# A change to a kernel

A Trainium2 kernel in Tile for eight cores. Each change is traced through the code before it is run; then its result is given, and at the end why.

## The inputs

From the reference program:

~~~python
kernel_name = 'mk_cond_seq_d1_seqx_r2_fb68ff'
~~~

The reference program's inputs, by name, type and shape, before any split over the cores:

~~~text
x: bfloat16 [64, 128, 512]
cond_2048: bfloat16 [64, 1024]
L0_cond_ln_g: bfloat16 [512]
L0_cond_ln_b: bfloat16 [512]
L0_cond_ada_w: bfloat16 [1536, 1024]
L0_cond_ada_b: bfloat16 [1536]
L0_cond_in_proj_w: bfloat16 [2048, 512]
L0_cond_conv_w: bfloat16 [1024, 4]
L0_cond_conv_b: bfloat16 [1024]
L0_cond_x_proj_w: bfloat16 [96, 1024]
L0_cond_dt_proj_w: bfloat16 [1024, 64]
L0_cond_dt_proj_b: bfloat16 [1024]
L0_cond_A_log: bfloat16 [1024, 16]
L0_cond_D_param: bfloat16 [1024]
L0_cond_out_proj_w: bfloat16 [512, 1024]
~~~

## The kernel

This version passes the check below. Lines that stand in the diff are not repeated here, as marked.

~~~python
# ... lines 1 to 3 stand in the diff
BF = mybir.dt.bfloat16
F32 = mybir.dt.float32
AF = mybir.ActivationFunctionType
# ... lines 7 to 17 stand in the diff
    nc = tc.nc
# ... lines 19 to 32 stand in the diff
        ones1 = big("ones1", [1, 256])
        inT = big("inT", [128, 4, 2048])
        outT = big("outT", [128, 8, 512])
        xpT = big("xpT", [128, 8, 96])
        dtT = big("dtT", [65, 1024])
        convd = big("convd", [128, 8, 5, 128])
        convb = big("convb", [1, 1024])
        Arep = big("Arep", [128, 1024])
        Srep = big("Srep", [128, 512])
        Trep = big("Trep", [128, 512])
        Grep = big("Grep", [128, 512])
# ... lines 44 to 145 stand in the diff
            nc.vector.tensor_tensor(Srep[:], sc1[:], lgr[:], ALU.mult)
# ... lines 147 to 334 stand in the diff
~~~

## The check

Each version is built for the chip and then run in the instruction-level simulator with its race detector on. The run must end, and the outputs must be finite and agree with the reference within bounds. A version can fail by a data race, a semaphore race, a deadlock, NaN or inf, wrong values, a read of memory that it has not written, or a refusal by the build. The simulator fills memory that was never written with NaN and refuses most reads of bytes that still belong to an earlier tile. Tile gives a tile its slot at its first write; tiles of one tag take their slots in the order in which the code first writes them, while other ready work may be reordered; a deadlock over slots is found when the kernel is built.

## Change 1, to the kernel above

~~~diff
--- before.py
+++ after.py
@@ -1,3 +1,4 @@
+from contextlib import ExitStack
 from concourse import mybir, bass
 from concourse.libnrt import PhysicalAddress, logical_to_physical_core_id, get_dma_mask_from_physical
 import concourse.tile as tile
@@ -7,11 +8,12 @@
 ALU = mybir.AluOpType
 ET = mybir.EngineType
 PSUM = bass.MemoryType.PSUM
+AX = mybir.AxisListType
+TS = 16
 TD = 32
 NCH = 128 // TD
-TS = 16
-SUBS = TD // TS
 TA = 4
+ND = 320
 def input_shard_spec():
     return {"x": (("core_a", "core_b", "hbm"), None, None), "cond_2048": (("core_a", "core_b", "hbm"), None)}
 def kernel(tc, ins, outs):
@@ -19,14 +21,16 @@
     out = outs[0]
     P = {k[len("L0_cond_"):]: v for k, v in ins.items() if k.startswith("L0_cond_")}
     x, cond = ins["x"], ins["cond_2048"]
-    pid = nc.partition_id()
-    recv = nc.dram_tensor("recv", [8, 128, 8 * 512], BF)
+    pid = nc.sync.partition_id()
+    recv = nc.dram_tensor("recv", [8, 8, 128, 512], BF)
     def dap(t, off, ap):
         return bass.AP(tensor=t, offset=off, ap=ap)
-    from contextlib import ExitStack
-    with ExitStack() as es:
+    es = ExitStack()
+    with es:
         cst = es.enter_context(tc.sbuf_pool(name="cst", bufs=1))
-        drp = es.enter_context(tc.tile_pool(name="drp", bufs=2, space=bass.MemoryType.DRAM))
+        wk = es.enter_context(tc.sbuf_pool(name="wk", bufs=2))
+        drp = es.enter_context(tc.tile_pool(name="drp", bufs=3, space=bass.MemoryType.DRAM))
+        pd = es.enter_context(tc.tile_pool(name="pd", bufs=2, space=PSUM))
         def big(name, shape, dt=BF):
             return cst.tile(shape, dt, name=name)
         ident = big("ident", [128, 128])
@@ -44,102 +48,91 @@
         msk = big("msk", [128, TS, 8, 16])
         sel = big("sel", [128, TS])
         bm = big("bm", [128, TS, 8])
-        obuf = big("obuf", [128, 8, 512])
+        bmt = big("bmt", [128, 8, 16])
         xall = big("xall", [128, 8, 512])
         mv = big("mv", [128, 8, 2], F32)
         rstd = big("rstd", [128, 8], F32)
-        for i in range(8):
-            nc.gpsimd.dma_start(out=xall[:, i], in_=x[:, i * TS:i * TS + TS, :])
-        for i in range(8):
-            st = cst.tile([128, 6], F32, name="st", bufs=2)
-            nc.vector.bn_stats(st[:], xall[:, i])
-            nc.vector.bn_aggr(mv[:, i], st[:])
-        nc.vector.tensor_scalar(rstd[:], mv[:, :, 1], 1e-5, None, ALU.add)
-        nc.scalar.activation(rstd[:], rstd[:], AF.Sqrt)
-        nc.vector.reciprocal(rstd[:], rstd[:])
-        with tc.sbuf_pool(name="ld", bufs=1) as ld, tc.tile_pool(name="pw", bufs=4, space=PSUM) as pw:
+        def pdt():
+            return pd.tile([128, 512], F32, name="pdt")
+        def pdb():
+            return pd.tile([128, 1024], BF, name="pdb", tag="pdt")
+        with tc.sbuf_pool(name="ld", bufs=1) as ld, tc.tile_pool(name="pw", bufs=2, space=PSUM) as pw:
             crep = ld.tile([128, 1024], BF, name="crep")
-            nc.sync.dma_start(out=crep[:], in_=dap(cond, 0, [[1024, 8], [0, 16], [1, 1024]]))
-            adan = ld.tile([128, 12, 1024], BF, name="adan")
-            nc.sync.dma_start(out=adan[:], in_=P["ada_w"][:, :].rearrange("(o p) d -> p o d", p=128))
-            inn = ld.tile([128, 16, 512], BF, name="inn")
-            nc.scalar.dma_start(out=inn[:], in_=P["in_proj_w"][:, :].rearrange("(o p) d -> p o d", p=128))
-            outn = ld.tile([128, 4, 1024], BF, name="outn")
-            nc.scalar.dma_start(out=outn[:], in_=P["out_proj_w"][:, :].rearrange("(o p) d -> p o d", p=128))
-            xpn = ld.tile([96, 1024], BF, name="xpn")
-            nc.sync.dma_start(out=xpn[:], in_=P["x_proj_w"][:, :])
-            dtn = ld.tile([128, 8, 64], BF, name="dtn")
-            nc.sync.dma_start(out=dtn[:], in_=P["dt_proj_w"][:, :].rearrange("(o p) d -> p o d", p=128))
-            nc.sync.dma_start(out=dtT[64:65, :], in_=P["dt_proj_b"][:].unsqueeze(0))
-            nc.sync.dma_start(out=convb[:], in_=P["conv_b"][:].unsqueeze(0))
-            coef = ld.tile([128, 8, 5], BF, name="coef")
-            nc.sync.dma_start(out=coef[:, :, 0:4], in_=P["conv_w"][:, :].rearrange("(o p) k -> p o k", p=128))
-            nc.sync.dma_start(out=coef[:, :, 4:5], in_=P["D_param"][:].rearrange("(o p) -> p o", p=128).unsqueeze(2))
-            alog = ld.tile([128, 8, 16], BF, name="alog")
-            nc.sync.dma_start(out=alog[:], in_=P["A_log"][:, :].rearrange("(o p) k -> p o k", p=128))
+            nc.scalar.dma_start(out=crep[:], in_=dap(cond, 0, [[1024, 8], [0, 16], [1, 1024]]))
+            adaT = ld.tile([128, 8, 1536], BF, name="adaT")
+            for k in range(8):
+                nc.sync.dma_start_transpose(out=adaT[:, k], in_=P["ada_w"][:, 128 * k:128 * k + 128])
+            for i in range(8):
+                nc.gpsimd.dma_start(out=xall[:, i], in_=x[:, i * TS:i * TS + TS, :])
+            for k in range(4):
+                nc.sync.dma_start_transpose(out=inT[:, k], in_=P["in_proj_w"][:, 128 * k:128 * k + 128])
             adab = ld.tile([1, 1536], BF, name="adab")
-            nc.sync.dma_start(out=adab[:], in_=P["ada_b"][:].unsqueeze(0))
+            nc.scalar.dma_start(out=adab[:], in_=P["ada_b"][:].unsqueeze(0))
             lgr = ld.tile([128, 512], BF, name="lgr")
             lbr = ld.tile([128, 512], BF, name="lbr")
-            nc.sync.dma_start(out=lgr[:], in_=dap(P["ln_g"], 0, [[0, 128], [1, 512]]))
-            nc.sync.dma_start(out=lbr[:], in_=dap(P["ln_b"], 0, [[0, 128], [1, 512]]))
+            nc.scalar.dma_start(out=lgr[:], in_=dap(P["ln_g"], 0, [[0, 128], [1, 512]]))
+            nc.scalar.dma_start(out=lbr[:], in_=dap(P["ln_b"], 0, [[0, 128], [1, 512]]))
+            coef = ld.tile([128, 8, 5], BF, name="coef")
+            nc.scalar.dma_start(out=coef[:, :, 0:4], in_=P["conv_w"][:, :].rearrange("(o p) k -> p o k", p=128))
+            nc.scalar.dma_start(out=coef[:, :, 4:5], in_=P["D_param"][:].rearrange("(o p) -> p o", p=128).unsqueeze(2))
+            nc.scalar.dma_start(out=convb[:], in_=P["conv_b"][:].unsqueeze(0))
+            dtn = ld.tile([128, 8, 64], BF, name="dtn")
+            nc.scalar.dma_start(out=dtn[:], in_=P["dt_proj_w"][:, :].rearrange("(o p) d -> p o d", p=128))
+            nc.scalar.dma_start(out=dtT[64:65, :], in_=P["dt_proj_b"][:].unsqueeze(0))
+            alog = ld.tile([128, 8, 16], BF, name="alog")
+            nc.scalar.dma_start(out=alog[:], in_=P["A_log"][:, :].rearrange("(o p) k -> p o k", p=128))
+            xpn = ld.tile([96, 1024], BF, name="xpn")
+            nc.scalar.dma_start(out=xpn[:], in_=P["x_proj_w"][:, :])
+            for k in range(8):
+                nc.sync.dma_start_transpose(out=outT[:, k], in_=P["out_proj_w"][:, 128 * k:128 * k + 128])
             nc.gpsimd.memset(ident[:], 1.0)
             nc.gpsimd.affine_select(out=ident[:], in_=ident[:], compare_op=ALU.is_equal, fill=0.0, base=0,
                                     pattern=[[-1, 128]], channel_multiplier=1)
             nc.gpsimd.memset(ones1[:], 1.0)
+            for m in range(8):
+                for k in range(5):
+                    eng = nc.vector if (m * 5 + k) % 3 else nc.gpsimd
+                    eng.tensor_tensor(convd[:, m, k], ident[:], coef[:, m, k:k + 1].broadcast_to([128, 128]), ALU.mult)
             nc.gpsimd.memset(msk[:], 1.0)
             nc.gpsimd.affine_select(out=msk[:], in_=msk[:], compare_op=ALU.is_equal, fill=0.0, base=0,
                                     pattern=[[-1, TS], [-16, 8], [0, 16]], channel_multiplier=1)
             self_ = ld.tile([128, TS], F32, name="self_")
-            nc.vector.tensor_reduce(self_[:], msk[:, :, :, 0], mybir.AxisListType.X, ALU.add)
+            nc.vector.tensor_reduce(self_[:], msk[:, :, :, 0], AX.X, ALU.add)
             nc.vector.tensor_copy(sel[:], self_[:])
-            nc.gpsimd.memset(bm[:], 1.0)
-            nc.gpsimd.affine_select(out=bm[:], in_=bm[:], compare_op=ALU.is_ge, fill=0.0, base=0,
-                                    pattern=[[0, TS], [-16, 8]], channel_multiplier=1)
-            nc.gpsimd.affine_select(out=bm[:], in_=bm[:], compare_op=ALU.is_ge, fill=0.0, base=15,
-                                    pattern=[[0, TS], [16, 8]], channel_multiplier=-1)
-            nc.gpsimd.tensor_tensor(convd[:].rearrange("p m k j -> p (m k) j"),
-                                    ident[:].unsqueeze(1).broadcast_to([128, 40, 128]),
-                                    coef[:].rearrange("p m k -> p (m k)").unsqueeze(2).broadcast_to([128, 40, 128]),
-                                    ALU.mult)
-            ev = [0]
-            def evac(o, i):
-                ev[0] += 1
-                if ev[0] % 2:
-                    nc.vector.tensor_copy(o, i)
-                else:
-                    nc.scalar.copy(o, i)
-            def transposes(dst, blocks, rows=128):
+            for m_, pat in ((bm, [0, TS, 8]), (bmt, [8, 0, 16])):
+                p1 = [[0, TS], [-16, 8]] if m_ is bm else [[-16, 8], [0, 16]]
+                p2 = [[0, TS], [16, 8]] if m_ is bm else [[16, 8], [0, 16]]
+                nc.gpsimd.memset(m_[:], 1.0)
+                nc.gpsimd.affine_select(out=m_[:], in_=m_[:], compare_op=ALU.is_ge, fill=0.0, base=0,
+                                        pattern=p1, channel_multiplier=1)
+                nc.gpsimd.affine_select(out=m_[:], in_=m_[:], compare_op=ALU.is_ge, fill=0.0, base=15,
+                                        pattern=p2, channel_multiplier=-1)
+            def transposes(eng, dst, blocks, rows=128):
                 pt = pw.tile([128, 8, 128], BF, name="pt")
                 w = blocks[0].shape[0]
                 for i, b in enumerate(blocks):
                     nc.tensor.transpose(pt[0:rows, i, 0:w], b, ident[0:w, 0:w])
-                evac(dst, pt[0:rows, 0:len(blocks), 0:w])
-            aexp = ld.tile([128, 8, 16], BF, name="aexp")
-            aexf = ld.tile([128, 8, 16], F32, name="aexf")
-            nc.scalar.activation(aexf[:], alog[:], AF.Exp)
-            nc.vector.tensor_scalar(aexp[:], aexf[:], -1.0, None, ALU.mult)
-            ar = ld.tile([128, 8, 8, 16], BF, name="ar")
-            nc.vector.tensor_copy(ar[:], aexp[:].unsqueeze(2).broadcast_to([128, 8, 8, 16]))
-            transposes(Arep[:].rearrange("p (m d) -> p m d", m=8), [ar[:, m].rearrange("p b n -> p (b n)") for m in range(8)])
-            for k in range(4):
-                for h in range(2):
-                    transposes(inT[:, k, 1024 * h:1024 * h + 1024].rearrange("p (m d) -> p m d", m=8),
-                               [inn[:, 8 * h + m, 128 * k:128 * k + 128] for m in range(8)])
+                if eng is nc.vector:
+                    eng.tensor_copy(dst, pt[0:rows, 0:len(blocks), 0:w])
+                else:
+                    eng.copy(dst, pt[0:rows, 0:len(blocks), 0:w])
             csil = ld.tile([128, 1024], BF, name="csil")
             nc.scalar.activation(csil[:], crep[:], AF.Silu)
             cT = ld.tile([128, 8, 128], BF, name="cT")
-            transposes(cT[:], [csil[:, 128 * k:128 * k + 128] for k in range(8)])
-            adaT = ld.tile([128, 8, 12, 128], BF, name="adaT")
+            transposes(nc.vector, cT[:], [csil[:, 128 * k:128 * k + 128] for k in range(8)])
+            pa = pw.tile([128, 3, 512], F32, name="pa", bufs=1)
             for k in range(8):
-                transposes(adaT[:, k, 0:8], [adan[:, o, 128 * k:128 * k + 128] for o in range(8)])
-                transposes(adaT[:, k, 8:12], [adan[:, o, 128 * k:128 * k + 128] for o in range(8, 12)])
-            pa = pw.tile([128, 3, 512], F32, name="pa", bufs=1)
-            for j in range(3):
-                for k in range(8):
-                    nc.tensor.matmul(pa[:, j], cT[:, k], adaT[:, k, 4 * j:4 * j + 4].rearrange("p a b -> p (a b)"),
-                                     start=k == 0, stop=False)
+                for j in (1, 0, 2):
+                    nc.tensor.matmul(pa[:, j], cT[:, k], adaT[:, k, 512 * j:512 * j + 512], start=k == 0, stop=False)
+            for j in (1, 0, 2):
                 nc.tensor.matmul(pa[:, j], ones1[:, 0:128], adab[:, 512 * j:512 * j + 512], start=False, stop=True)
+            for i in range(8):
+                st = cst.tile([128, 6], F32, name="st", bufs=2)
+                nc.vector.bn_stats(st[:], xall[:, i])
+                nc.vector.bn_aggr(mv[:, i], st[:])
+            nc.vector.tensor_scalar(rstd[:], mv[:, :, 1], 1e-5, None, ALU.add)
+            nc.scalar.activation(rstd[:], rstd[:], AF.Sqrt)
+            nc.vector.reciprocal(rstd[:], rstd[:])
             sc1 = ld.tile([128, 512], F32, name="sc1")
             tmp = ld.tile([128, 512], F32, name="tmp")
             nc.vector.tensor_scalar(sc1[:], pa[:, 1], 1.0, None, ALU.add)
@@ -147,188 +140,291 @@
             nc.vector.tensor_tensor(tmp[:], sc1[:], lbr[:], ALU.mult)
             nc.vector.tensor_tensor(Trep[:], tmp[:], pa[:, 0], ALU.add)
             nc.scalar.copy(Grep[:], pa[:, 2])
-            transposes(xpT[:], [xpn[:, 128 * k:128 * k + 128] for k in range(8)])
-            transposes(dtT[0:64, :].rearrange("p (m d) -> p m d", m=8), [dtn[:, m] for m in range(8)], rows=64)
-            for k in range(8):
-                transposes(outT[:, k].rearrange("p (m d) -> p m d", m=4),
-                           [outn[:, m, 128 * k:128 * k + 128] for m in range(4)])
-        wk = es.enter_context(tc.sbuf_pool(name="wk", bufs=2))
-        ap_ = es.enter_context(tc.sbuf_pool(name="ap", bufs=5))
-        gp = es.enter_context(tc.sbuf_pool(name="gp", bufs=6))
-        pd = es.enter_context(tc.tile_pool(name="pd", bufs=2, space=PSUM))
-        ph = es.enter_context(tc.tile_pool(name="ph", bufs=2, space=PSUM))
-        py = es.enter_context(tc.tile_pool(name="py", bufs=1, space=PSUM))
-        def pdt():
-            return pd.tile([128, 512], F32, name="pdt")
-        def pdb():
-            return pd.tile([128, 1024], BF, name="pdb", tag="pdt")
+            transposes(nc.scalar, xpT[:], [xpn[:, 128 * k:128 * k + 128] for k in range(8)])
+            transposes(nc.scalar, dtT[0:64, :].rearrange("p (m d) -> p m d", m=8), [dtn[:, m] for m in range(8)], rows=64)
+            aexp = ld.tile([128, 8, 16], BF, name="aexp")
+            aexf = ld.tile([128, 8, 16], F32, name="aexf")
+            nc.scalar.activation(aexf[:], alog[:], AF.Exp)
+            nc.vector.tensor_scalar(aexp[:], aexf[:], -1.0, None, ALU.mult)
+            ar = ld.tile([128, 8, 8, 16], BF, name="ar")
+            nc.vector.tensor_copy(ar[:], aexp[:].unsqueeze(2).broadcast_to([128, 8, 8, 16]))
+            transposes(nc.vector, Arep[:].rearrange("p (m d) -> p m d", m=8),
+                       [ar[:, m].rearrange("p b n -> p (b n)") for m in range(8)])
         xin_prev = [None]
+        blocks = {}
         def dense(c):
-            xnT = wk.tile([128, 4, 8, TD], BF, name="xnT")
-            xts = []
-            for s in range(SUBS):
-                t0 = c * TD + s * TS
-                i = c * SUBS + s
-                xt = xall[:, i]
-                xts.append(xt)
+            xhs = []
+            for s in range(2):
+                i = 2 * c + s
                 xh = wk.tile([128, 512], BF, name="xh")
-                nc.vector.tensor_scalar(xh[:], xt, mv[:, i, 0:1], rstd[:, i:i + 1], ALU.subtract, ALU.mult)
-                nc.gpsimd.tensor_tensor(xh[:], xh[:], Srep[:], ALU.mult)
-                nc.gpsimd.tensor_tensor(xh[:], xh[:], Trep[:], ALU.add)
-                pt = pdb()
+                nc.vector.tensor_scalar(xh[:], xall[:, i], mv[:, i, 0:1], rstd[:, i:i + 1], ALU.subtract, ALU.mult)
+                nc.vector.tensor_tensor(xh[:], xh[:], Srep[:], ALU.mult)
+                xhs.append(xh)
+                yield
+            xnT = wk.tile([128, 4, 2, 128], BF, name="xnT")
+            for s in range(2):
+                pt = pdt()
                 for k in range(4):
-                    nc.tensor.transpose(pt[:, 128 * k:128 * k + 128], xh[:, 128 * k:128 * k + 128], ident[:])
-                nc.scalar.copy(xnT[:, :, :, s * TS:s * TS + TS],
-                               pt[:, 0:512].rearrange("p (k b t) -> p k b t", k=4, b=8))
-            xin = wk.tile([128, 8, 8, TD + 3], BF, name="xin")
-            sz = wk.tile([128, 8, 8, TD], BF, name="sz")
-            u = wk.tile([128, 8, 8, TD], BF, name="u")
+                    ks = slice(128 * k, 128 * k + 128)
+                    nc.tensor.matmul(pt[:, ks], xhs[s][:, ks], ident[:], start=k == 0, stop=False, skip_group_check=True)
+                    nc.tensor.matmul(pt[:, ks], Trep[:, ks], ident[:], start=False, stop=k == 3, skip_group_check=True)
+                nc.scalar.copy(xnT[:, :, s], pt[:].rearrange("p (k t) -> p k t", k=4))
+                yield
+            xin = wk.tile([128, 8, 2, 8, TS + 3], BF, name="xin")
+            sz = wk.tile([128, 8, 2, 128], BF, name="sz", bufs=3)
+            u = wk.tile([128, 8, 2, 128], BF, name="u")
             if c == 0:
-                nc.gpsimd.memset(xin[:, :, :, 0:3], 0.0)
+                nc.gpsimd.memset(xin[:, :, 0, :, 0:3], 0.0)
             else:
-                nc.gpsimd.tensor_copy(xin[:, :, :, 0:3], xin_prev[0][:, :, :, TD:TD + 3])
+                nc.gpsimd.tensor_copy(xin[:, :, 0, :, 0:3], xin_prev[0][:, :, 1, :, TS:TS + 3])
             xin_prev[0] = xin
-            NT = 8 * TD
-            G = 512 // NT
-            for m in range(0, 16, G):
+            for m in range(0, 16, 2):
                 pp = pdt()
-                for g in range(G):
+                for g in range(2):
                     for k in range(4):
-                        nc.tensor.matmul(pp[:, g * NT:g * NT + NT], inT[:, k, 128 * (m + g):128 * (m + g) + 128],
-                                         xnT[:, k].rearrange("p b t -> p (b t)"), start=k == 0, stop=k == 3)
-                pv = pp[:].rearrange("p (g b t) -> p g b t", g=G, b=8)
+                        nc.tensor.matmul(pp[:, g * 256:g * 256 + 256], inT[:, k, 128 * (m + g):128 * (m + g) + 128],
+                                         xnT[:, k].rearrange("p s t -> p (s t)"), start=k == 0, stop=k == 3)
+                    if g == 0:
+                        yield
                 if m < 8:
-                    nc.vector.tensor_copy(xin[:, m:m + G, :, 3:3 + TD], pv)
+                    nc.scalar.copy(xin[:, m:m + 2, :, :, 3:3 + TS].rearrange("p g s b t -> p g (s b) t"),
+                                   pp[:].rearrange("p (g q t) -> p g q t", g=2, t=TS))
                 else:
-                    nc.scalar.activation(sz[:, m - 8:m - 8 + G], pv, AF.Silu)
-            for m in range(0, 8, G):
+                    nc.scalar.activation(sz[:, m - 8:m - 6], pp[:].rearrange("p (g s t) -> p g s t", g=2, s=2), AF.Silu)
+                if m == 6:
+                    nc.gpsimd.tensor_copy(xin[:, :, 1, :, 0:3], xin[:, :, 0, :, TS:TS + 3])
+                yield
+            for m in range(0, 8, 2):
                 pp = pdt()
-                for g in range(G):
-                    o = pp[:, g * NT:g * NT + NT]
+                for g in range(2):
+                    o = pp[:, g * 256:g * 256 + 256]
                     for k in range(4):
-                        nc.tensor.matmul(o, convd[:, m + g, k], xin[:, m + g, :, k:k + TD], start=k == 0, stop=False)
-                    nc.tensor.matmul(o, convb[:, 128 * (m + g):128 * (m + g) + 128], ones1[:, 0:NT], start=False, stop=True)
-                nc.scalar.activation(u[:, m:m + G], pp[:].rearrange("p (g b t) -> p g b t", g=G, b=8), AF.Silu)
+                        nc.tensor.matmul(o, convd[:, m + g, k],
+                                         xin[:, m + g, :, :, k:k + TS].rearrange("p s b t -> p (s b) t"),
+                                         start=k == 0, stop=False)
+                    nc.tensor.matmul(o, convb[:, 128 * (m + g):128 * (m + g) + 128], ones1[:], start=False, stop=True)
+                    if g == 0:
+                        yield
+                nc.scalar.activation(u[:, m:m + 2], pp[:].rearrange("p (g s t) -> p g s t", g=2, s=2), AF.Silu)
+                yield
             pr = pdt()
             for k in range(8):
-                nc.tensor.matmul(pr[0:64, 0:NT], xpT[:, k, 0:64], u[:, k].rearrange("p b t -> p (b t)"),
+                nc.tensor.matmul(pr[0:64, 0:256], xpT[:, k, 0:64], u[:, k].rearrange("p s t -> p (s t)"),
                                  start=k == 0, stop=k == 7)
-            dr = wk.tile([65, 8, TD], BF, name="dr")
+            dr = wk.tile([65, 2, 128], BF, name="dr")
             nc.gpsimd.memset(dr[64:65], 1.0)
-            nc.scalar.copy(dr[0:64], pr[0:64, 0:NT].rearrange("p (b t) -> p b t", b=8))
-            res = []
-            for s in range(SUBS):
-                ts = slice(s * TS, s * TS + TS)
-                us = wk.tile([128, 8, 8, TS], BF, name="us")
-                nc.gpsimd.tensor_copy(us[:], u[:, :, :, ts])
-                drs = wk.tile([65, 8, TS], BF, name="drs")
-                nc.gpsimd.tensor_copy(drs[:], dr[:, :, ts])
+            nc.scalar.copy(dr[0:64], pr[0:64, 0:256].rearrange("p (s t) -> p s t", s=2))
+            yield
+            dts, dus = [], []
+            for s in range(2):
                 dt = wk.tile([128, 1024], BF, name="dt")
                 for j in range(2):
                     pp = pdt()
-                    nc.tensor.matmul(pp[:], drs[:].rearrange("p b t -> p (b t)"), dtT[:, 512 * j:512 * j + 512],
-                                     start=True, stop=True)
+                    nc.tensor.matmul(pp[:], dr[:, s], dtT[:, 512 * j:512 * j + 512], start=True, stop=True)
                     nc.scalar.activation(dt[:, 512 * j:512 * j + 512], pp[:], AF.Softplus)
                 scr = drp.tile([8, TS, 1024], BF, name="scr")
                 nc.sync.dma_start(out=scr[:, :, :].rearrange("b t d -> (b t) d"), in_=dt[:])
+                blocks[2 * c + s] = dict(scr=scr, sz=sz, u=u, s=s)
+                dts.append(dt)
+                yield
+            for s in range(2):
+                R = blocks[2 * c + s]
                 ut = pdb()
                 for m in range(8):
-                    nc.tensor.transpose(ut[:, 128 * m:128 * m + 128], us[:, m].rearrange("p b t -> p (b t)"), ident[:])
-                du = wk.tile([128, 1024], BF, name="du", bufs=2 * SUBS)
-                nc.vector.tensor_tensor(du[:], ut[:], dt[:], ALU.mult)
+                    nc.tensor.transpose(ut[:, 128 * m:128 * m + 128], u[:, m, s], ident[:])
+                du = wk.tile([128, 1024], BF, name="du", bufs=4)
+                nc.vector.tensor_tensor(du[:], ut[:], dts[s][:], ALU.mult)
+                R["du"] = du
+                yield
                 pb = pdt()
                 for k in range(8):
-                    nc.tensor.matmul(pb[:, 0:32], us[:, k].rearrange("p b t -> p (b t)"), xpT[:, k, 64:96],
-                                     start=k == 0, stop=k == 7)
+                    nc.tensor.matmul(pb[:, 0:32], u[:, k, s], xpT[:, k, 64:96], start=k == 0, stop=k == 7)
                 bc = wk.tile([128, 32], BF, name="bc")
-                nc.vector.tensor_copy(bc[:], pb[:, 0:32])
-                Bs = wk.tile([128, TS, 8, 16], BF, name="Bs")
-                nc.vector.tensor_tensor(Bs[:].rearrange("p t b n -> p (t b) n"), msk[:].rearrange("p t b n -> p (t b) n"),
-                                        bc[:, 0:16].unsqueeze(1).broadcast_to([128, 8 * TS, 16]), ALU.mult)
+                nc.scalar.copy(bc[:], pb[:, 0:32])
+                yield
+                Bs = wk.tile([128, TS, 8, 16], BF, name="Bs", bufs=3)
+                for h in range(2):
+                    hs = slice(8 * h, 8 * h + 8)
+                    nc.vector.tensor_tensor(Bs[:, hs].rearrange("p t b n -> p (t b) n"),
+                                            msk[:, hs].rearrange("p t b n -> p (t b) n"),
+                                            bc[:, 0:16].unsqueeze(1).broadcast_to([128, 64, 16]), ALU.mult)
+                    if h == 0:
+                        yield
+                R["Bs"] = Bs
                 Cm = wk.tile([128, 8, 16], BF, name="Cm")
-                nc.vector.tensor_tensor(Cm[:], bmt[:], bc[:, 16:32].unsqueeze(1).broadcast_to([128, 8, 16]), ALU.mult)
+                nc.gpsimd.tensor_tensor(Cm[:], bmt[:], bc[:, 16:32].unsqueeze(1).broadcast_to([128, 8, 16]), ALU.mult)
+                cb = wk.tile([128, 16], F32, name="cb")
+                cb1 = wk.tile([128, 1], F32, name="cb1")
+                nc.vector.tensor_tensor(cb[:], bc[:, 0:16], bc[:, 16:32], ALU.mult)
+                nc.vector.tensor_reduce(cb1[:], cb[:], AX.X, ALU.add)
+                dcb = wk.tile([128, 128], BF, name="dcb", bufs=3)
+                nc.gpsimd.tensor_scalar(dcb[:], ident[:], cb1[:], None, ALU.mult)
+                R["dcb"] = dcb
+                yield
                 pc = pdt()
                 nc.tensor.matmul(pc[:, 0:TS], Cm[:].rearrange("p b n -> p (b n)"), sel[:], start=True, stop=True)
                 cc_ = wk.tile([128, TS], BF, name="cc_")
-                nc.vector.tensor_copy(cc_[:], pc[:, 0:TS])
-                Cb = wk.tile([128, TS, 8], BF, name="Cb")
-                nc.vector.tensor_tensor(Cb[:], bm[:], cc_[:].unsqueeze(2).broadcast_to([128, TS, 8]), ALU.mult)
-                cb = wk.tile([128, 16], F32, name="cb")
-                cb1 = wk.tile([128, 1], F32, name="cb1")
-                nc.vector.tensor_tensor(cb[:], bc[:, 0:16], bc[:, 16:32], ALU.mult)
-                nc.vector.tensor_reduce(cb1[:], cb[:], mybir.AxisListType.X, ALU.add)
-                dcb = wk.tile([128, 128], BF, name="dcb")
-                nc.vector.tensor_scalar(dcb[:], ident[:], cb1[:], None, ALU.mult)
-                res.append(dict(scr=scr, us=us, du=du, Bs=Bs, Cb=Cb, dcb=dcb, xt=xts[s], sz=sz, ts=ts))
-            return res
-        bmt = big("bmt", [128, 8, 16])
-        nc.gpsimd.memset(bmt[:], 1.0)
-        nc.gpsimd.affine_select(out=bmt[:], in_=bmt[:], compare_op=ALU.is_ge, fill=0.0, base=0,
-                                pattern=[[-16, 8], [0, 16]], channel_multiplier=1)
-        nc.gpsimd.affine_select(out=bmt[:], in_=bmt[:], compare_op=ALU.is_ge, fill=0.0, base=15,
-                                pattern=[[16, 8], [0, 16]], channel_multiplier=-1)
-        Hprev = [None, None]
-        def block(i, R):
-            Y = py.tile([128, 8, 8, TS], F32, name="Y")
-            for m in range(8):
-                ym = Y[:, m].rearrange("p b t -> p (b t)")
-                nc.tensor.matmul(ym, convd[:, m, 4], R["us"][:, m].rearrange("p b t -> p (b t)"),
-                                 start=m % 4 == 0, stop=False, skip_group_check=True)
+                nc.scalar.copy(cc_[:], pc[:, 0:TS])
+                Cb = wk.tile([128, TS, 8], BF, name="Cb", bufs=3)
+                nc.gpsimd.tensor_tensor(Cb[:], bm[:], cc_[:].unsqueeze(2).broadcast_to([128, TS, 8]), ALU.mult)
+                R["Cb"] = Cb
+                yield
+        ap_ = es.enter_context(tc.sbuf_pool(name="ap", bufs=4))
+        gp = es.enter_context(tc.sbuf_pool(name="gp", bufs=6))
+        ph = es.enter_context(tc.tile_pool(name="ph", bufs=2, space=PSUM))
+        py = es.enter_context(tc.tile_pool(name="py", bufs=1, space=PSUM))
+        ats = {}
+        def decay_load(q):
+            i, r = divmod(q * TA, TS)
+            at = ap_.tile([128, TA, 1024], BF, name="at")
+            nc.sync.dma_start(out=at[:], in_=blocks[i]["scr"][:, r:r + TA, :].rearrange("b t d -> b (t d)")
+                              .unsqueeze(1).broadcast_to([8, 16, TA * 1024]))
+            ats[q] = at
+        def decay_mul(q, h):
+            at = ats[q]
+            r = slice(2 * h, 2 * h + 2)
+            nc.vector.tensor_tensor(at[:, r, 0:ND], at[:, r, 0:ND], Arep[:, 0:ND].unsqueeze(1).broadcast_to([128, 2, ND]), ALU.mult)
+            nc.gpsimd.tensor_tensor(at[:, r, ND:1024], at[:, r, ND:1024],
+                                    Arep[:, ND:1024].unsqueeze(1).broadcast_to([128, 2, 1024 - ND]), ALU.mult)
+        def decay_exp(q, r):
+            nc.scalar.activation(ats[q][:, r], ats[q][:, r], AF.Exp)
+        H = [None, None]
+        g = {}
+        Y = {}
+        ypend = []
+        yready = set()
+        def inject(t, j):
+            i, tl = divmod(t, TS)
+            R = blocks[i]
+            h = ph.tile([128, 512], F32, name="H%d" % j)
+            nc.tensor.matmul(h[:], R["Bs"][:, tl].rearrange("p b n -> p (b n)"), R["du"][:, 512 * j:512 * j + 512],
+                             start=True, stop=t == 0)
+            return h
+        def carry(t, j, h):
+            nc.tensor.matmul(h[:], ident[:], g[t][:, 512 * j:512 * j + 512], start=False, stop=True)
+        def ydiag(i, half):
+            R = blocks[i]
+            if half == 0:
+                Y[i] = py.tile([128, 8, 8, TS], F32, name="Y")
+            for m in range(4 * half, 4 * half + 4):
+                ym = Y[i][:, m].rearrange("p b t -> p (b t)")
+                nc.tensor.matmul(ym, convd[:, m, 4], R["u"][:, m, R["s"]], start=m % 4 == 0, stop=False, skip_group_check=True)
                 nc.tensor.matmul(ym, R["du"][:, 128 * m:128 * m + 128], R["dcb"][:], start=False, stop=False,
                                  skip_group_check=True)
-            at = None
-            for tl in range(TS):
-                t = i * TS + tl
-                if tl % TA == 0:
-                    at = ap_.tile([128, TA, 1024], BF, name="at")
-                    nc.sync.dma_start(out=at[:], in_=R["scr"][:, tl:tl + TA, :].rearrange("b t d -> b (t d)")
-                                      .unsqueeze(1).broadcast_to([8, 16, TA * 1024]))
-                    nv = 2
-                    for q in range(TA):
-                        eng = nc.vector if q < 2 else nc.gpsimd
-                        eng.tensor_tensor(at[:, q], at[:, q], Arep[:], ALU.mult)
-                    nc.scalar.activation(at[:], at[:], AF.Exp)
-                first = t == 0
-                g = None if first else gp.tile([128, 1024], BF, name="g")
-                for j in range(2):
-                    js = slice(512 * j, 512 * j + 512)
-                    H = ph.tile([128, 512], F32, name="H%d" % j)
-                    nc.tensor.matmul(H[:], R["Bs"][:, tl].rearrange("p b n -> p (b n)"), R["du"][:, js],
-                                     start=True, stop=first)
-                    if not first:
-                        nc.vector.tensor_tensor(g[:, js], Hprev[j][:], at[:, tl % TA, js], ALU.mult)
-                        nc.tensor.matmul(H[:], ident[:], g[:, js], start=False, stop=True)
-                    Hprev[j] = H
-                if not first:
-                    for m in range(8):
-                        nc.tensor.matmul(Y[:, m, :, tl], g[:, 128 * m:128 * m + 128], R["Cb"][:, tl],
-                                         start=False, stop=tl == TS - 1 and m % 4 == 3, skip_group_check=True)
-            yg = wk.tile([128, 8, 8, TS], BF, name="yg")
-            nc.vector.tensor_tensor(yg[:], Y[:], R["sz"][:, :, :, R["ts"]], ALU.mult)
+            if half:
+                yready.add(i)
+        def ystep(t):
+            i, tl = divmod(t, TS)
+            for m in range(8):
+                nc.tensor.matmul(Y[i][:, m, :, tl], g[t][:, 128 * m:128 * m + 128], blocks[i]["Cb"][:, tl],
+                                 start=False, stop=tl == TS - 1 and m % 4 == 3, skip_group_check=True)
+            del g[t]
+        def finish_block(i):
+            R = blocks[i]
+            yg = wk.tile([128, 8, 128], BF, name="yg")
+            for half in range(2):
+                ms = slice(4 * half, 4 * half + 4)
+                nc.vector.tensor_tensor(yg[:, ms], Y[i][:, ms].rearrange("p m b t -> p m (b t)"),
+                                        R["sz"][:, ms, R["s"]], ALU.mult)
+            yield
+            if i < 7:
+                ydiag(i + 1, 0)
+                yield
+                ydiag(i + 1, 1)
+                yield
             po = pdt()
             for k in range(8):
-                nc.tensor.matmul(po[:], yg[:, k].rearrange("p b t -> p (b t)"), outT[:, k], start=k == 0, stop=k == 7)
-            o1 = wk.tile([128, 512], F32, name="o1")
+                nc.tensor.matmul(po[:], yg[:, k], outT[:, k], start=k == 0, stop=k == 7)
+                if k == 3:
+                    yield
+            o1 = wk.tile([128, 512], BF, name="o1")
+            ob = wk.tile([128, 512], BF, name="ob", bufs=3)
             nc.vector.tensor_tensor(o1[:], po[:], Grep[:], ALU.mult)
-            nc.vector.tensor_tensor(obuf[:, i], o1[:], R["xt"], ALU.add)
-        for c in range(NCH):
-            rs = dense(c)
-            for s in range(SUBS):
-                block(c * SUBS + s, rs[s])
-        with tc.collective(replica_groups=[list(range(8))], shared_outs=[recv[:, :, :]], sems=1) as cc:
-            (sem,) = cc.sems
+            (nc.gpsimd if i < 7 else nc.vector).tensor_tensor(ob[:], o1[:], xall[:, i], ALU.add)
+            yield
+            nc.sync.dma_start(out=out[0:8, TS * i:TS * i + TS, :], in_=ob[:])
             for arm in tc.SwitchCoreId([ET.Pool], n=128):
                 r = arm.logical % 8
                 base = arm.logical - r
                 phys0 = logical_to_physical_core_id(base, arm.node_id_4)
                 pa0 = PhysicalAddress.from_phys(phys0, node_id=arm.node_id_4)
                 mask = get_dma_mask_from_physical(int(arm) % 128, phys0)
-                cc.remote_dma(recv[r], obuf[:].rearrange("p i e -> p (i e)"), remote_sem=sem, pid=pa0.pnc,
-                              routing_id=pa0.rid, dma_engine_mask=mask)
-                if r == 0:
-                    cc.wait_inc(sem, 96, acquire=[recv[:, :, :]])
-        with tc.If(pid == 0):
-            for r in range(8):
-                for b in range(8):
-                    nc.sync.dma_start(out=out[8 * r + b].rearrange("(i t) e -> t i e", t=TS),
-                                      in_=recv[r, 16 * b:16 * b + 16].rearrange("t (i e) -> t i e", i=8))
+                if r:
+                    cc.remote_dma(recv[i, r], ob[:], remote_sem=cc.sems[i], pid=pa0.pnc, routing_id=pa0.rid,
+                                  dma_engine_mask=mask)
+                else:
+                    if i == 0:
+                        cc.wait_entry_barrier(synchronizes=[])
+                    cc.wait_inc(cc.sems[i], 80, acquire=[recv[i]])
+            yield
+        def collect(i):
+            nc.sync.dma_start(out=out[8:64, TS * i:TS * i + TS, :],
+                              in_=recv[i, 1:8].rearrange("r (b t) e -> (r b) (t e)", b=8), cond=pid == 0)
+        for _ in dense(0):
+            pass
+        for q in range(3):
+            decay_load(q)
+        for q in range(2):
+            for h in range(2):
+                decay_mul(q, h)
+        for r in range(TA):
+            decay_exp(0, r)
+        ydiag(0, 0)
+        ydiag(0, 1)
+        NQ = 128 // TA
+        with tc.collective(replica_groups=[list(range(8))], shared_outs=[recv[:, :, :, :]], sems=8) as cc, \
+                tc.manual_schedule(engines={ET.PE, ET.Activation, ET.DVE, ET.Pool, ET.SP}):
+            den = dense(1)
+            fin = None
+            H = [inject(0, 0), inject(0, 1)]
+            for t in range(128):
+                i, tl = divmod(t, TS)
+                q, r = divmod(t, TA)
+                if t:
+                    g[t] = gp.tile([128, 1024], BF, name="g")
+                Hn = [None, None]
+                for j in range(2):
+                    js = slice(512 * j, 512 * j + 512)
+                    if t:
+                        nc.vector.tensor_tensor(g[t][:, js], H[j][:], ats[q][:, r, js], ALU.mult)
+                        carry(t, j, Hc[j])
+                    cur = Hc[j] if t else H[j]
+                    H[j] = cur
+                    if t < 127:
+                        Hn[j] = inject(t + 1, j)
+                    if j == 0:
+                        if ypend and ypend[0] // TS in yready:
+                            ystep(ypend.pop(0))
+                    else:
+                        if len(ypend) > 1 and ypend[0] // TS in yready:
+                            ystep(ypend.pop(0))
+                if t:
+                    ypend.append(t)
+                Hc = Hn
+                if r == 0 and q + 3 < NQ:
+                    decay_load(q + 3)
+                if q + 2 < NQ and r in (1, 3):
+                    decay_mul(q + 2, r // 2)
+                if q + 1 < NQ:
+                    decay_exp(q + 1, r)
+                if tl == 0 and i:
+                    while ypend and ypend[0] // TS == i - 1:
+                        ystep(ypend.pop(0))
+                    fin = finish_block(i - 1)
+                elif fin is not None:
+                    if next(fin, "end") == "end":
+                        fin = None
+                if tl == 12 and i >= 1:
+                    collect(i - 1)
+                if den is not None:
+                    for _ in range(2):
+                        if next(den, "end") == "end":
+                            den = None
+                            break
+                if t % TD == TD - 6 and t // TD + 2 < NCH:
+                    den = dense(t // TD + 2)
+            while ypend:
+                ystep(ypend.pop(0))
+            for _ in finish_block(7):
+                pass
+            collect(7)
~~~

### Trace

1. Hunks in order.
 - Imports and constants: `ND = 320` is added, and TS and TD stay 16 and 32.
 - Setup: `recv` becomes [8, 8, 128, 512], `pid` comes from `nc.sync`, `wk` and `pd` open early, `drp` gets bufs=3.
 - Weights: `ada_w`, `in_proj_w` and `out_proj_w` arrive by `dma_start_transpose`. Masks and `convd` are rebuilt, and `pw` shrinks to two slots plus `pa`.
 - `dense` becomes a generator with layouts [.., s, (b t)].
 - `block` splits into `inject`, `carry`, `ydiag`, `ystep` and `finish_block`.
 - The end becomes a manually scheduled 128-step loop with eight semaphores, `remote_dma` per block, `wait_inc(..., 80)`, and `collect` with `cond=pid == 0`.

2. PSUM. During load: `pd` 2 banks, `pt` 2 × 2 KiB, `pa` 3, which is 7. Afterwards: `pd` 2, H0 and H1 twice each 4, `Y` 8·8·16·4 = 4096 B = 2. The total is exactly 8, after `pw` has closed. SBUF: constants near 59 KiB, `wk` near 73, `at` 32, `gp` 12 (the closed `ld` took about 46). This is far below 208 KiB.

3. Transposed loads. `adaT[:, k]` is [128, 1536] from a [1536, 128] slice, `inT[:, k]` [128, 2048], `outT[:, k]` [128, 512]. All are 2-byte and go to SBUF. Could two transposing streams meet? The Trainium skill says such streams corrupt each other; every one here is on `nc.sync`, so there is one stream. Each tile has a writer before its first matmul.

4. Dense layout. `xnT[:, k]` gives 256 columns ordered (s, b, t), and the `xin` write merges (s b) with strides 152 and 19, which is one step. History for s=1 is copied at m == 6, after m=6,7 are evacuated, from positions 16..18. The next chunk reads `xin_prev[0][:, :, 1, :, TS:TS + 3]`. The memset or copy fills s=0. Every conv column has a writer.
 The normalisation matmuls use `start=k == 0` once per bank. Later k find clear bits and overwrite, then `Trep` adds. That matches the skill's account of has_written.

5. Recurrence. At t=0, H holds inject(0) with stop True. At t=1, g[1] is H(0) times row 1, and `carry(1, j, Hc[j])` closes the group opened by inject(1) at t=0. inject(2) reuses H(0)'s slot after g[1] read it. At t=127 no injection follows. `Hc` is not touched at t=0, since `if t` guards it. Output: the diagonal comes from `ydiag`, the older state from `ystep`. t=0 needs no `ystep`.

6. Decay pipeline. At step 4q: load q+3, multiply q+2 at r=1,3, exponentiate q+1 row by row. With four `at` slots, load q+3 takes the slot of q-1, last read by g[4q-1] one step earlier. The ND split covers 0..319 and 320..1023, and ACT follows both engines' writes. Closed.

7. Generator timing. dense yields 2+2+16+8+1+2+10 = 41 times, two per step. dense(1) runs t=0..20, dense(2) t=27..47, dense(3) t=59..79. Block 2's `scr` is written by t=14 and first loaded at t=20. Block 4's is written near t=41 and loaded at t=52. scr(3) is written at t=15, after scr(0) was last loaded at t=0.

8. `Bs`, 3 slots: Bs(5) is written in call 39 at t=46 over Bs(2), whose last read, inject(47), is issued earlier in that step. Bs(7) at t=78 against inject(79) behaves the same way.

9. `Cb`, 3 slots: Cb(5) is written in call 41, t=47, over Cb(2). The readers of Cb(2) are the `ystep`s of 32..47. Steps 46 and 47 are still pending, and are issued at t=48. Does a write earlier in the code than the last reader close a cycle? Pool stops at Cb(5). PE must reach ystep(47): it needs carry(48) with g[48], `at` for q=12 (multiplied t=41,43, exponentiated t=44..47), Bs(3) and du(3). None of these is a Pool instruction behind Cb(5); the next Pool multiply is at t=49. PE advances and frees the slot. Cb(7) over Cb(4) at t=79/80 repeats it. Per-engine order has no cycle here, though this is the tightest slot.

10. `g`, 6 slots: in block 2, yready comes at t=35 after its step's pops, so pending is 32..35 and g[36] makes five live. It fits. `Y` has one slot: `yg` reads both halves in call 1, `ydiag` starts in call 2. `m % 4 == 0` starts each bank once. Closed.

11. `pdt`, 2 slots held across yields. `po` is held from tl=4 to tl=5. For dense(2) that is t=36, calls 19 and 20, one complete projection tile. Together they need two slots and `fin` runs first in the next step. No hold-and-wait results.

12. `u`, `sz`, `du`: u(2) overwrites u(0) after dense(2) starts at t=27, while ydiag(1) is at t=18,19. sz(3) replaces sz(0) after t=33. du(4), at t=43, replaces du(0). All are clear.

13. Semaphores. The old wait of 96 covered eight senders, the new 80 covers seven. With 16 for the removed self-send, 96 − 16 = 80 exactly, which also fits masks of mixed width (three 16s and four 8s). Each block has its own semaphore, waited on once. `collect(i - 1)` at tl=12 follows the acquire at tl=6 on recv[i-1]. Core 0 may stall Pool there, but the senders do not need core 0's progress after entry. For core 0, which no longer sends, an explicit entry wait is present.

14. Output. recv rows are (b t), so `"r (b t) e -> (r b) (t e)"` gives 56 rows into out[8:64]. ob goes to out[0:8]. Every core writes its own `out[0:8]`; only core 0 collects. The old kernel wrote only under `pid == 0`, so the other cores' outputs cannot be needed. Were `out` shared across cores, the writes would collide; the printed lines do not show sharing.

15. Operand rules. Pool touches no PSUM: `ut`, `po` and `Y` are read by DVE, `pb`, `pc` and `pr` by ACT. Reductions go to F32. VectorE takes one PSUM input at a time.

16. Forecast: no fault is certain. The riskiest access is Cb(5) over Cb(2), closed by `ystep(ypend.pop(0))` at t=48, which needs nothing queued behind Pool's stalled write. A slot deadlock is the residual risk. A pass is expected.

Verdict before the run: it passes the check (chance of passing: 73 in 100).

### Result

The version passed the check.

## Why change 1 passed

A near version read memory that it had not written, or went out of bounds:

~~~text
concourse.bass_interp.WorkerFailure: Worker process crashed during simulation: 1 (exit code 1), 2 (exit code 1), 3 (exit code 1), 4 (exit code 1), 5 (exit code 1), 6 (exit code 1), 7 (exit code 1), 8 (exit code 1)
Worker 1 raised RuntimeError: Attempt to read data for psum tensor Y_1236 (id: 94) accessed memory that's potentially conflicting with
- Y_645 (line 307, id: 31)
(The other workers' errors are in this exception's `raised`, and on stderr.)
~~~

From that version to this one:

~~~diff
--- before.py
+++ after.py
@@ -293,4 +293,5 @@
         Y = {}
         ypend = []
+        yready = set()
         def inject(t, j):
             i, tl = divmod(t, TS)
@@ -311,4 +312,6 @@
                 nc.tensor.matmul(ym, R["du"][:, 128 * m:128 * m + 128], R["dcb"][:], start=False, stop=False,
                                  skip_group_check=True)
+            if half:
+                yready.add(i)
         def ystep(t):
             i, tl = divmod(t, TS)
@@ -391,8 +394,8 @@
                         Hn[j] = inject(t + 1, j)
                     if j == 0:
-                        if ypend and Y.get(ypend[0] // TS) is not None:
+                        if ypend and ypend[0] // TS in yready:
                             ystep(ypend.pop(0))
                     else:
-                        if len(ypend) > 1 and Y.get(ypend[0] // TS) is not None:
+                        if len(ypend) > 1 and ypend[0] // TS in yready:
                             ystep(ypend.pop(0))
                 if t:
~~~

The change splits the start of `Y` over two calls: `ydiag(i + 1, 0)` writes m 0 to 3 at tl=2 and `ydiag(i + 1, 1)` writes m 4 to 7 at tl=3. Meanwhile `ystep` accumulates into all eight m with `start=False`. `Y` has one slot of two banks, so until tl=3 its second bank still holds the earlier block's data.

`yready.add(i)` runs only when `half` is 1, and both pops inside the `j` loop require `ypend[0] // TS in yready`. For block 1 the halves are issued at t=18 and at the end of t=19, so `ystep(16)` is first issued at t=20.

The near version tested `Y.get(ypend[0] // TS) is not None`, true from t=18. By the code, t=19 then popped steps 16 and 17 ahead of the second half. An accumulating matmul reads its PSUM destination, which fits the message: a read for `Y_1236` that conflicts with `Y_645`. That these are blocks 1 and 0 is likely; the message names only tiles.

The deciding rule comes from the check's text and the message: most reads of bytes that still belong to an earlier tile are refused. By the PSUM page, the later start of m=4 would clear that bank's bits and the second half would overwrite the contributions of steps 16 and 17; this was not run.

On a chip. No chip run of this version is shown, and a pass in the simulator leaves that open.

The trace in hindsight. The decisive order is in step 10: "yready comes at t=35 after its step's pops". That is correct, but it was used only to count `g` slots; no step asked whether `ystep` could fall between the two `ydiag` halves, and step 16 named `Cb` instead.

Step 12 is false in "du(4), at t=43": du(4) is call 32 of dense(2), and t=27+k issues calls 2k+1 and 2k+2, so it falls at t=42. Step 13 is false in "Core 0 may stall Pool there": `wait_inc` here executes nothing and holds no engine, and this core's later reads and writes of `recv[i]` wait for the count.

The split of 80 into three 16s and four 8s in step 13 was a guess; the pass supports the total. The pass also settles step 9's slot doubt, which is one for the build, and, for the simulator, step 14's output doubt.

To carry over. When a PSUM tile's opening matmuls are split over several scheduled calls, check that no accumulating matmul is issued until every bank that it writes has been opened; that the tile object exists does not show this.
